# A change to a kernel

A Trainium2 kernel in raw Bass. Each change is traced through the code before it is run; then its result is given, and at the end why.

## The inputs

From the reference program:

~~~python
kernel_name = 'mk_xattn_ffn_d2_seqx_r4_27e445'
~~~

The reference program's inputs, by name, type and shape:

~~~text
x: float32 [4, 512, 256]
ctx_1024: float32 [4, 1601, 256]
mask_Bx1xSxS2_ik1: int32 [4, 1, 512, 1601]
L0_xattn_Wq: float32 [256, 256]
L0_xattn_bq: float32 [256]
L0_xattn_Wk: float32 [256, 256]
L0_xattn_bk: float32 [256]
L0_xattn_Wv: float32 [256, 256]
L0_xattn_bv: float32 [256]
L0_ffn_w_q: float32 [256, 512]
L0_ffn_w_k: float32 [256, 512]
L0_ffn_w_gate: float32 [256, 64]
L0_ffn_value_experts: float32 [8, 8, 256, 64]
L0_ffn_output_experts: float32 [8, 8, 64, 256]
L1_xattn_wq_w: float32 [256, 256]
L1_xattn_wq_b: float32 [256]
L1_xattn_wk_w: float32 [256, 256]
L1_xattn_wk_b: float32 [256]
L1_xattn_wv_w: float32 [256, 256]
L1_xattn_wv_b: float32 [256]
L1_xattn_fo_w: float32 [256, 256]
L1_xattn_fo_b: float32 [256]
L1_ffn_gate_weight: float32 [32, 256]
L1_ffn_gate_up_proj: float32 [32, 384, 256]
L1_ffn_down_proj: float32 [32, 256, 192]
~~~

## The kernel

This version passes the check below. Parts that the changes do not touch are left out, as marked.

~~~python
from contextlib import ExitStack, contextmanager
import numpy as np
import concourse.bass as bass
from concourse import mybir
ALU = mybir.AluOpType
ACT = mybir.ActivationFunctionType
AX_X = mybir.AxisListType.X
F32 = mybir.dt.float32
BF16 = mybir.dt.bfloat16
I32 = mybir.dt.int32
P = 128
NB, S, D = 4, 512, 256
SK = 1601
NT = S // P
NC = D // P
NKT = -(-SK // P)
KW = [min(P, SK - P * i) for i in range(NKT)]
# ... lines 18 to 21 left out
SCALE_A = float(D) ** -0.5
HB, DB, EB = 8, 64, 8
SCALE_B = float(DB) ** -0.5
NJ = EB // 2
HC, DC = 16, 16
SCALE_C = float(D) ** -0.5
# ... lines 28 to 30 left out
TERMS = [(0, 0), (0, 1), (0, 2), (1, 0), (1, 1), (2, 0)]
KROWS = len(TERMS) * DC
MASKED = -1e20
# ... lines 34 to 39 stand in the diff
class Build:
    def __init__(self, nc, ctx):
        self.nc, self.ctx = nc, ctx
        self.sems = []
    def sb(self, ctx, name, shape, dt=F32):
        return ctx.enter_context(self.nc.sbuf_tensor(name, shape, dt))
    def sem(self, name):
        s = self.ctx.enter_context(self.nc.semaphore(name))
        self.sems.append(s)
        return s
# ... lines 50 to 57 left out
class NormSems:
    def __init__(self, k, layer):
        self.stats = k.sem(f"{layer}_stats")
        self.aggr = k.sem(f"{layer}_aggr")
        self.std = k.sem(f"{layer}_std")
        self.rstd = k.sem(f"{layer}_rstd")
        self.normed = k.sem(f"{layer}_normed")
        self.turned = k.sem(f"{layer}_turned")
        self.xT_a = k.sem(f"{layer}_xT_a")
        self.xT_v = k.sem(f"{layer}_xT_v")
def norm_vector(v, k, n, x, xn):
    for t in range(NT):
        v.bn_stats(k.stats[:, t, :], x[:, t, :]).then_inc(n.stats, 1)
    for t in range(NT):
        v.wait_ge(n.stats, t + 1)
        v.bn_aggr(k.mv[:, t, :], k.stats[:, t, :]).then_inc(n.aggr, 1)
    v.wait_ge(n.std, 1)
    v.reciprocal(k.rstd[:, :], k.std[:, :]).then_inc(n.rstd, 1)
    v.wait_ge(n.rstd, 1)
    for t in range(NT):
        v.tensor_scalar(xn[:, t, :], x[:, t, :], k.mv[:, t, 0:1], k.rstd[:, t:t + 1],
                        ALU.subtract, ALU.mult).then_inc(n.normed, 1)
# ... lines 80 to 82 left out
def norm_tensor(pe, k, n, xn):
    for t in range(NT):
        pe.wait_ge(n.normed, t + 1)
        for c in range(NC):
            mm = pe.transpose(k.ps[:, c, t * P:(t + 1) * P], xn[:, t, c * P:(c + 1) * P], k.ident[:, :])
    mm.then_inc(n.turned, 1)
def turned_scalar(act, k, n, xT):
    act.wait_ge(n.turned, 1)
    k.nc.scalar.copy(xT[:, 0, :], k.ps[:, 0, :]).then_inc(n.xT_a, 1)
def turned_vector(v, k, n, xT):
    v.wait_ge(n.turned, 1)
    v.tensor_copy(xT[:, 1, :], k.ps[:, 1, :]).then_inc(n.xT_v, 1)
def turned_wait(eng, n):
    eng.wait_ge(n.xT_a, 1)
    eng.wait_ge(n.xT_v, 1)
# ... lines 98 to 110 stand in the diff
            g.memset(k.sel[:, :, :], 0.0).then_inc(ones_done, 1)
            g.memset(k.onesb[:, :], 1.0).then_inc(ones_done, 1)
            g.memset(k.before[:, :], 0.0).then_inc(ones_done, 1)
            g.wait_ge(ones_done, 6)
            g.affine_select(out=k.before[:, :], in_=k.before[:, :], compare_op=ALU.is_ge, fill=1.0, base=0,
                            pattern=[[-1, P]], channel_multiplier=1).then_inc(sel_done, 1)
            for m in (k.ident, k.identb):
                g.affine_select(out=m[:, :], in_=m[:, :], compare_op=ALU.not_equal, fill=1.0, base=0,
                                pattern=[[-1, P]], channel_multiplier=1).then_inc(sel_done, 1)
            g.affine_select(out=k.causal[:, :], in_=k.causal[:, :], compare_op=ALU.is_ge, fill=MASKED, base=0,
                            pattern=[[-1, P]], channel_multiplier=1).then_inc(sel_done, 1)
            for part in range(3):
                g.wait_ge(sel_done, 4 + part)
                v = k.sel[:, :, :].rearrange("p j (a i) -> p j a i", a=2)
                g.affine_select(out=v, in_=v, compare_op=ALU.not_equal, fill=1.0, base=-EB * part,
                                pattern=[[-2, NJ], [-1, 2], [0, DB]], channel_multiplier=1).then_inc(sel_done, 1)
# ... lines 127 to 140 stand in the diff
        @block.sync
        def _(sp):
            n = 0
            for dst, src in k.weights(A):
# ... lines 145 to 155 stand in the diff
    k.ld_vx, k.ld_ox = k.sem("ld_vx"), k.sem("ld_ox")
    nc, ps = k.nc, k.ps
    n = NormSems(k, "na")
    (ld_x, ld_ctxT, ld_ctx, q_mm, q_ev, qk_mm, qk_ev, kb_mm, kb_ev, s_mm, top, top2, bias, exped, turned,
     pt_v, pt_a, pv_mm, o_ev, f_mm, f_ev, rsum, xb_done) = (
        k.sem("a_" + x) for x in (
# ... lines 162 to 167 stand in the diff
        kb = k.sb(own, "a_kb", [P, NT])
        mx = k.sb(own, "a_mx", [P, 3, NT])
        rs = k.sb(own, "a_rs", [P, 2, NT])
# ... lines 171 to 175 left out
        block = own.enter_context(nc.Block())
        @block.sync
        def _(sp):
            sp.dma_start(k.x[:, :, :], A["x"][bass.ds(b, 1)].rearrange("a (t p) d -> p (a t) d", p=P)).then_inc(ld_x, 16)
            sp.dma_start(ctxT[:, :, :], A["ctxT"][bass.ds(b, 1)].rearrange("a (c p) s -> p (a c) s", p=P)).then_inc(ld_ctxT, 16)
            sp.dma_start(ctxN[:, 0:NKT - 1, :], A["ctx"][bass.ds(b, 1), 0:P * (NKT - 1)].rearrange(
                "a (t p) d -> p (a t) d", p=P)).then_inc(ld_ctx, 16)
            sp.dma_start(ctxN[0:KW[-1], NKT - 1, :], A["ctx"][bass.ds(b, 1), P * (NKT - 1):SK].rearrange(
                "a p d -> p (a d)")).then_inc(ld_ctx, 16)
            for c in range(NC):
                sp.dma_start(k.vxB[:, c], A["B_vx"][c * P:(c + 1) * P].rearrange("p h n -> p h n")).then_inc(k.ld_vx, 16)
            for a in range(2):
                for h in range(0, HB, 4):
                    sp.dma_start(k.oxB[a * DB:(a + 1) * DB, h:h + 4], A["B_ox"][h:h + 4, :, a].rearrange(
                        "h j p n -> p h j n")).then_inc(k.ld_ox, 16)
        @block.gpsimd
        def _(g):
# ... lines 193 to 199 stand in the diff
            turned_wait(pe, n)
            for m in range(NC):
                for c in range(NC):
# ... lines 203 to 216 left out
            def scores(t):
# ... lines 218 to 220 left out
                else:
                    pe.wait_ge(exped, t)
# ... lines 223 to 227 left out
            def turn(t):
                pe.wait_ge(exped, t + 1)
                for g in range(NKC):
# ... lines 231 to 239 left out
                    mm.then_inc(turned, 1)
            def context(t):
# ... lines 242 to 246 left out
                else:
                    pe.wait_ge(o_ev, t)
# ... lines 249 to 253 left out
            def project(t):
                pe.wait_ge(o_ev, t + 1)
# ... lines 256 to 269 left out
        def _(act):
# ... lines 271 to 276 left out
            for i in range(NT + 1):
                if i < NT:
                    act.wait_ge(bias, i + 1)
                    if i >= 2:
                        act.wait_ge(turned, NKC * (i - 1))
                    nc.scalar.activation(prob[:, i % 2, :], ps[:, 0:4, :].rearrange("p a n -> p (a n)")[:, 0:SK],
                                         ACT.Exp, bias=mx[:, 2, i:i + 1], scale=SCALE_A,
                                         accum_out=rs[:, 0, i:i + 1]).then_inc(exped, 1)
                if i >= 1:
                    t = i - 1
                    for g in (1, 3):
                        act.wait_ge(turned, NKC * t + g + 1)
                        w = min(4, NKT - 4 * g)
                        rows = P if w == 4 else KW[-1]
                        nc.scalar.copy(pT[0:rows, 4 * g:4 * g + w, :],
                                       ps[0:rows, 4 + g % 2, 0:w * P].rearrange("p (a n) -> p a n", n=P)).then_inc(pt_a, 1)
                    act.wait_ge(pv_mm, t + 1)
                    nc.scalar.copy(oT[:, :, :].rearrange("p c n -> p (c n)"), ps[:, 6, 0:D]).then_inc(o_ev, 1)
        @block.vector
        def _(v):
            v.wait_ge(ld_x, 16)
# ... lines 298 to 305 left out
            def finish(t):
                v.wait_ge(exped, t + 1)
# ... lines 308 to 311 left out
                v.scalar_tensor_tensor(out=k.x[:, t, :], in0=ps[:, 7, 0:D], scalar=rs[:, 1, t:t + 1],
                                       in1=xb[:, t, :], op0=ALU.mult, op1=ALU.add).then_inc(f_ev, 1)
            for i in range(NT + 2):
                if i < NT:
                    v.wait_ge(s_mm, i + 1)
                    v.tensor_reduce(mx[:, 0, i:i + 1], ps[:, 0:4, :].rearrange("p a n -> p (a n)")[:, 0:SK],
                                    AX_X, ALU.max).then_inc(top, 1)
# ... lines 319 to 331 left out
def attention_b(k, A, b):
    nc, ps = k.nc, k.ps
    n = NormSems(k, "nb")
    (qk_mm, q_ev, k_ev, g_mm, g_exp, g_one, g_sig, g_top, g_eq, g_key, g_first, g_pick, g_gm, val_mm, val_mul,
     val_sum, val_two, s_mm, top, exped, rinv, gp_done, turned, g_turned, ev_a, ev_v, pv_mm, o_ev, sel_mm, out_mm, x_done, zero_q, split) = (
# ... lines 337 to 345 left out
    with ExitStack() as own:
# ... lines 347 to 363 left out
        block = own.enter_context(nc.Block())
        @block.gpsimd
        def _(g):
            g.memset(qz[:, :, :], 0.0).then_inc(zero_q, 1)
            for u in range(HB * NT):
                h, t = u // NT, u % NT
                g.wait_ge(val_sum, u + 1)
                g.tensor_copy(val[:, t, h, 1, :], val[:, t, h, 0, :]).then_inc(val_two, 1)
        @block.tensor
        def _(pe):
# ... lines 374 to 468 left out
        def _(act):
# ... lines 470 to 503 left out
        def _(v):
# ... lines 505 to 515 left out
            wide = [P, NT * HB, EB]
# ... lines 517 to 592 left out
def context_c(k, A, b):
    nc, ps = k.nc, k.ps
    ld_ctxT = [k.sem(f"x_ld_ctxT{i}") for i in range(2)]
    (k_mm, k_ev, v_mm, v_ev, split_k, stored) = (
        k.sem("x_" + x) for x in ("k_mm", "k_ev", "v_mm", "v_ev", "split_k", "stored"))
    with ExitStack() as own:
        kf = k.sb(own, "x_kf", [P, NC, SK])
        k3 = k.sb(own, "x_k3", [P, 2, 3, NC, SK], BF16)
        rest = k.sb(own, "x_rest", [P, 2, SK])
        vf = k.sb(own, "x_vf", [P, 2, NKT, D])
        ctxT = k.sb(own, "x_ctxT", [P, 2, NC, SK])
        block = own.enter_context(nc.Block())
        @block.sync
        def _(sp):
            for r in range(2):
                sp.dma_start(ctxT[:, r], A["ctxT"][bass.ds(2 * b + r, 1)].rearrange("a (c p) s -> p (a c) s", p=P)).then_inc(ld_ctxT[r], 16)
            for r in range(2):
                for m in range(NC):
                    sp.wait_ge(split_k, 4 * (NC * r + m + 1))
                    sp.dma_start(k.k_parts[bass.ds(2 * b + r, 1), :, m * P:(m + 1) * P, :].rearrange("a i p s -> p (a i) s"),
                                 k3[:, r, :, m, :]).then_inc(stored, 16)
                sp.wait_ge(v_ev, NKT * (r + 1))
                sp.dma_start(k.v_all[bass.ds(2 * b + r, 1), :, 0:NKT - 1].rearrange("a p t d -> p (a t) d"),
                             vf[:, r, 0:NKT - 1]).then_inc(stored, 16)
                sp.dma_start(k.v_all[bass.ds(2 * b + r, 1), 0:KW[-1], NKT - 1].rearrange("a p d -> p (a d)"),
                             vf[0:KW[-1], r, NKT - 1]).then_inc(stored, 16)
            sp.wait_ge(stored, 16 * 2 * (NC + 2))
        @block.tensor
        def _(pe):
            for r in range(2):
                pe.wait_ge(ld_ctxT[r], 16)
                for m in range(NC):
                    for i in range(NKC):
                        if r + m:
                            pe.wait_ge(k_ev, NKC * (NC * r + m - 1) + i + 1)
                        for c in range(NC):
                            mm = pe.matmul(ps[:, i, 0:KC[i]], k.wkC[:, c, m * P:(m + 1) * P],
                                           ctxT[:, r, c, i * BANK:i * BANK + KC[i]], start=c == 0, stop=c == NC - 1)
                        mm.then_inc(k_mm, 1)
                for i in range(NKT):
                    n = NKT * r + i
                    if n >= 4:
                        pe.wait_ge(v_ev, n - 3)
                    for c in range(NC):
                        mm = pe.matmul(ps[0:KW[i], 4 + n % 4, 0:D], ctxT[:, r, c, i * P:i * P + KW[i]], k.wvC[:, c, :],
                                       start=c == 0, stop=c == NC - 1)
                    mm.then_inc(v_mm, 1)
        @block.scalar
        def _(act):
            for r in range(2):
                for m in range(NC):
                    if r:
                        act.wait_ge(split_k, 4 * (m + 1) - 2)
                    for i in range(NKC):
                        act.wait_ge(k_mm, NKC * (NC * r + m) + i + 1)
                        nc.scalar.activation(kf[:, m, i * BANK:i * BANK + KC[i]], ps[:, i, 0:KC[i]], ACT.Identity,
                                             bias=k.bkC[:, m:m + 1]).then_inc(k_ev, 1)
        @block.vector
        def _(v):
            at = 0
            for r in range(2):
                for m in range(NC):
                    v.wait_ge(k_ev, NKC * (NC * r + m + 1))
                    if at >= 8:
                        v.wait_ge(split_k, at - 4)
                    at = split3(v, split_k, at, kf[:, m, :], [k3[:, r, i, m, :] for i in range(3)], rest[:, m % 2, :])
                for i in range(NKT):
                    n = NKT * r + i
                    v.wait_ge(v_mm, n + 1)
                    v.tensor_tensor(vf[0:KW[i], r, i, :], ps[0:KW[i], 4 + n % 4, 0:D], k.bvC[0:KW[i], :], ALU.add).then_inc(v_ev, 1)
def attention_c(k, A, b):
    nc, ps = k.nc, k.ps
    n = NormSems(k, "nc")
    ld_maskN = [k.sem(f"c_ld_maskN{i}") for i in range(2)]
    ld_maskT = [k.sem(f"c_ld_maskT{i}") for i in range(2)]
    (ld_v, v_ev, q_mm, q_ev, split_q, stored, biasN, biasT, tail) = (
        k.sem("c_" + x) for x in ("ld_v", "v_ev", "q_mm", "q_ev", "split_q", "stored", "biasN", "biasT", "tail"))
    ld_k = [k.sem(f"d_ld_k{i}") for i in range(NS)]
    ld_q = [k.sem(f"d_ld_q{i}") for i in range(NS)]
    (ld_m, mx_mm, mx_v, neg, split_m, m_turned, m_row, s_mm, exped, pv_mm, acc_ev, acc_turned, o_rec,
     o_nat, o_turned, oT_a, oT_v, f_mm, f_ev, xb_done, saved, ones) = (
        k.sem("d_" + x) for x in (
# ... lines 675 to 677 left out
    with ExitStack() as own:
# ... lines 679 to 685 left out
        acc = k.sb(own, "d_acc", [P, S])
# ... lines 687 to 696 left out
        qf, rest = oT, oN[:, :, :].rearrange("p t d -> p (t d)").rearrange("p (c s) -> p c s", c=NC)
        vf = prob[:, :, :, :].rearrange("p a h s -> p (a h s)")[:, 0:NKT * D].rearrange("p (t d) -> p t d", d=D)
        block = own.enter_context(nc.Block())
# ... lines 700 to 705 left out
        def _(sp):
# ... lines 707 to 715 left out
            sp.wait_ge(stored, 16)
            load_maskN(1)
            sp.dma_start(vf[:, 0:NKT - 1, :], k.v_all[bass.ds(b, 1), :, 0:NKT - 1, :].rearrange("a p t d -> p (a t) d")).then_inc(ld_v, 16)
            sp.dma_start(vf[0:KW[-1], NKT - 1, :], k.v_all[bass.ds(b, 1), 0:KW[-1], NKT - 1, :].rearrange("a p d -> p (a d)")).then_inc(ld_v, 16)
# ... lines 720 to 722 left out
            for j, (i, w) in enumerate(pairs):
                if j >= 2:
                    sp.wait_ge(biasT, j - 1)
                rows = KW[i + w - 1]
# ... lines 727 to 731 left out
            for g in range(NG):
# ... lines 733 to 736 left out
                if g >= 1 and g + NS - 1 < NG:
                    sp.wait_ge(s_mm, 2 * NKT * g)
# ... lines 739 to 745 stand in the diff
            for i in range(NS):
                g.memset(kS[KROWS:KROWS + 3, i, :, :].rearrange("p h s -> p (h s)").bitcast(F32), TWO_ONES).then_inc(ones, 1)
            g.wait_ge(ones, NS)
            g.tensor_tensor(xb[:, :, :], k.x[:, :, :], k.boC[:, :].unsqueeze(1).to_broadcast([P, NT, D]),
                            ALU.add).then_inc(xb_done, 1)
            g.memset(vaug[:, :, :, DC:DC + 1], 1.0).then_inc(tail, 1)
            g.memset(vaug[:, :, :, DC + 1:VW], 0.0).then_inc(tail, 1)
            for j, (i, w) in enumerate(pairs):
                g.wait_ge(ld_maskT[j % 2], 16 * (j // 2 + 1))
                g.tensor_scalar(maskT[0:KW[i], i:i + w, :], rawT[0:KW[i], j % 2, 0:w, :], 0.0, MASKED, ALU.is_equal,
                                ALU.mult).then_inc(biasT, 1)
        @block.tensor
        def _(pe):
# ... lines 759 to 776 left out
            def scores(g, i, a, between):
# ... lines 778 to 783 left out
                if g + i >= 1:
                    pe.wait_ge(exped, 2 * (NKT * g + i) - 1 + a)
# ... lines 786 to 793 left out
            def values(g, i, between):
                w = KW[i]
                pe.wait_ge(exped, 2 * (NKT * g + i) + 2)
# ... lines 797 to 842 left out
            for t in range(NT):
                if t == 0:
                    pe.wait_ge(exped, 2 * NKT * NG)
# ... lines 846 to 859 left out
        def _(act):
# ... lines 861 to 867 left out
            act.dma_start(k.q_parts.rearrange("i (c p) s -> p i c s", p=P), q3[:, :, :, :]).then_inc(stored, 16)
            act.wait_ge(stored, 16)
# ... lines 870 to 875 left out
            for g in range(NG):
                for i in range(NKT):
                    w = KW[i]
                    for a in range(2):
# ... lines 880 to 882 left out
                        nc.scalar.activation(prob[0:w, i % 2, 2 * a:2 * a + 2, :], ps[0:w, 2 * a:2 * a + 2, :],
                                             ACT.Exp, scale=SCALE_C).then_inc(exped, 1)
# ... lines 885 to 887 left out
                nc.scalar.copy(acc[:, :], ps[:, 4, :]).then_inc(acc_ev, 1)
# ... lines 889 to 891 left out
        def _(v):
            def maxima(g):
                for u in range(NU):
# ... lines 895 to 900 left out
                    v.tensor_tensor_reduce(bank, bank, maskN[:, t, i * BANK:i * BANK + KC[i]], 1.0, -3.0e38,
                                           ALU.add, ALU.max, mp[:, t, h, i:i + 1]).then_inc(mx_v, 1)
# ... lines 903 to 916 left out
            def outputs(g):
# ... lines 918 to 921 left out
                v.tensor_tensor(oN[:, :, GH * DC * g:GH * DC * (g + 1)].rearrange("p t (h c) -> p t h c", h=GH),
                                o[:, :, :, 0:DC], rec[:, :, :].unsqueeze(3).to_broadcast([P, NT, GH, DC]),
                                ALU.mult).then_inc(o_nat, 1)
            norm_vector(v, k, n, k.x, k.xn)
            turned_vector(v, k, n, k.xT)
            def bias(t):
                v.wait_ge(ld_maskN[t % 2], 16 * (t // 2 + 1))
                v.tensor_scalar(maskN[:, t, :], rawN[:, t % 2, :], 0.0, MASKED, ALU.is_equal,
                                ALU.mult).then_inc(biasN, 1)
# ... lines 931 to 944 left out
            v.tensor_copy(oT[:, 1, :], ps[:, 1, :]).then_inc(oT_v, 1)
            v.wait_ge(xb_done, 1)
# ... lines 947 to 988 stand in the diff
                                   stop=t == NT and i == NT - 1)
                if t < NT:
                    mm = pe.matmul(ps[:, 3, t * ED:(t + 1) * ED], k.before[:, :], selb[:, t, :], start=t == 0, stop=True)
            mm.then_inc(counted, 1)
        @block.scalar
        def _(act):
            norm_scalar(act, k, n)
# ... lines 996 to 1004 stand in the diff
            lps = ps[:, 2, 0:NT * ED].rearrange("p (t e) -> p t e", e=ED)
            v.tensor_reduce(lmax[:, :], lps, AX_X, ALU.max).then_inc(l_top, 1)
            v.wait_ge(l_top, 1)
            v.tensor_tensor(logit[:, :, :], lps, lmax[:, :].unsqueeze(2).to_broadcast(wide), ALU.subtract).then_inc(l_sub, 1)
            v.wait_ge(exped, 1)
            for t in range(NT):
                v.max(best[:, t, :], e[:, t, :]).then_inc(top8, 1)
            for t in range(NT):
# ... lines 1013 to 1099 stand in the diff
                pe.wait_ge(ld[e % NE], 48 * (e // NE + 1))
                if e >= 2:
                    pe.wait_ge(bT_ev, e - 1)
                for c in range(NC):
                    for s in range(2):
                        mm = pe.transpose(ps[:, e % 2, c * CAP + s * P:c * CAP + (s + 1) * P],
                                          buf[:, e % NE, s, c * P:(c + 1) * P], k.ident[:, :])
                mm.then_inc(turned, 1)
# ... lines 1108 to 1114 stand in the diff
                                       down[:, e % NE, j, :], start=j == 0, stop=j == 1)
                mm.then_inc(d_mm, 1)
            turn(0)
            for e in range(ED):
                if e + 1 < ED:
                    turn(e + 1)
                pe.wait_ge(bT_ev, e + 1)
                if e >= 2:
                    pe.wait_ge(h_done, e - 1)
                for part, done in ((0, g_mm), (1, u_mm)):
                    for j in range(2):
                        for c in range(NC):
                            mm = pe.matmul(ps[0:FH, 2 + 2 * part + e % 2, j * CAP:(j + 1) * CAP],
                                           up[:, e % NE, c, part * FD + j * FH:part * FD + (j + 1) * FH],
                                           bT[:, e % 2, c, :], start=c == 0, stop=c == NC - 1)
                    mm.then_inc(done, 1)
                if e >= 1:
                    out_of(e - 1)
# ... lines 1133 to 1169 stand in the diff
                if e >= 2:
                    v.wait_ge(d_mm, e - 1)
                v.tensor_tensor(hT[:, e % 2].rearrange("p c s -> p (c s)"), sg[:, e % 2].rearrange("p c s -> p (c s)"),
                                ps[0:FH, 4 + e % 2, :], ALU.mult).then_inc(h_done, 1)
# ... lines 1174 to 1230 stand in the diff
        def sb(name, shape, dt=F32):
            return self.sb(ctx, name, shape, dt)
        def dram(name, shape, dt):
            return nc.dram_tensor(name, shape, dt, kind="Internal").ap()
        self.ps = ctx.enter_context(nc.psum_tensor("ps", [P, 8, BANK], F32))
# ... lines 1236 to 1238 left out
        self.sel = sb("sel", [P, NJ, P], BF16)
# ... lines 1240 to 1246 left out
        self.xn = sb("xn", [P, NT, D])
        self.xT = sb("xT", [P, NC, S])
# ... lines 1249 to 1252 left out
        self.wqB, self.wkB = (sb(x, [P, NC, HB * DB]) for x in ("wqB", "wkB"))
        self.wgB = sb("wgB", [P, NC, HB * EB])
        self.wqC, self.wkC, self.wvC, self.woC = (sb(x, [P, NC, D]) for x in ("wqC", "wkC", "wvC", "woC"))
# ... lines 1256 to 1276 stand in the diff
                         (self.wvC, "C_wv"), (self.woC, "C_wo"), (self.wgD, "D_wg")):
            yield dst[:, :, :], A[src].rearrange("(c p) n -> p c n", p=P)
        for dst, src in ((self.bqA, "A_bq"), (self.bkA, "A_bk"), (self.bqC, "C_bq"), (self.bkC, "C_bk")):
            yield dst[:, :], A[src]
        for dst, src in ((self.bvA, "A_bv"), (self.bvC, "C_bv"), (self.boC, "C_bo")):
            yield dst[:, :], A[src].partition_broadcast(P)
def program(nc, A, out):
    with ExitStack() as whole:
        k = Row(nc, whole)
        with k.semaphores():
            setup(k, A)
        with nc.Fori(0, NB // 2) as b:
            with k.semaphores():
                context_c(k, A, b)
        with nc.Fori(0, NB) as b:
            with k.semaphores(), ExitStack() as second:
                k.vxB = k.sb(second, "vxB", [P, NC, HB, EB * DB])
                k.oxB = k.sb(second, "oxB", [P, HB, NJ, D])
                attention_a(k, A, b)
# ... lines 1296 to 1305 stand in the diff
    vx, ox = _np.asarray(i["L0_ffn_value_experts"]), _np.asarray(i["L0_ffn_output_experts"])
    ctx, mask = _np.asarray(i["ctx_1024"]), _np.asarray(i["mask_Bx1xSxS2_ik1"])[:, 0]
    T = lambda x: _np.asarray(x).T
    cols = lambda x: _np.asarray(x).reshape(-1, 128).T
    a = {
        "x": i["x"], "ctx": ctx, "ctxT": ctx.transpose(0, 2, 1), "mask": mask, "maskT": mask.transpose(0, 2, 1),
# ... lines 1312 to 1324 left out
def kernel(**inputs):
# ... lines 1326 to 1328 left out
    arrays, A = {}, {}
    for name, a in layouts(inputs).items():
        arrays[f"in_{name}"] = a
        A[name] = nc.dram_tensor(f"in_{name}", a.shape, mybir.dt.from_np(a.dtype), kind="ExternalInput").ap()
# ... lines 1333 to 1336 left out
~~~

## The check

Each version is built for the chip and then run in the instruction-level simulator with its race detector on. The run must end, and the outputs must be finite and agree with the reference within bounds. A version can fail by a data race, a semaphore race, a deadlock, NaN or inf, wrong values, a read of memory that it has not written, or a refusal by the build. The simulator fills memory that was never written with NaN and refuses most reads of bytes that still belong to an earlier tile.

## Change 1, to the kernel above

~~~diff
--- before.py
+++ after.py
@@ -34,6 +34,9 @@
 ED, KD = 32, 8
 CAP, FD = 256, 192
 NSLOT = ED * CAP
+NTOK = NB * S
+WEIGHT, TOKEN = D, D + ED
+ROW = TOKEN + 1
 NE = 6
 ZFILL = NSLOT // S
 TWO_ONES = float(np.array(0x3F803F80, np.uint32).view(np.float32))
@@ -98,13 +101,23 @@
 def setup(k, A):
     nc = k.nc
     ones_done, sel_done, loaded, eps_done = (k.sem(x) for x in ("set_zero", "set_sel", "set_weights", "set_eps"))
-    zeros_done = k.sem("set_zeros")
+    zeros_done, numbered = k.sem("set_zeros"), k.sem("set_numbers")
     with nc.Block(no_gpsimd_drain=True) as block:
         @block.gpsimd
         def _(g):
-            g.wait_ge(zeros_done, 2)
+            number = k.xr[:, :, TOKEN:ROW].bitcast(I32)
+            for half in range(2):
+                g.iota(number[half * P // 2:(half + 1) * P // 2], pattern=[[1, NT], [0, 1]], base=NTOK,
+                       channel_multiplier=NT).then_inc(numbered, 1)
+                g.wait_ge(numbered, half + 1)
+            g.iota(k.token[:, :], pattern=[[P, NT]], base=0, channel_multiplier=1).then_inc(numbered, 1)
+            g.wait_ge(numbered, 3)
+            g.wait_ge(zeros_done, 1)
             for i in range(ZFILL):
-                g.dma_start(k.table_in.rearrange("(i p t) d -> i p t d", i=ZFILL, p=P)[i], k.xr[:, :, :]).then_inc(k.scattered, 16)
+                g.dma_start(k.table.rearrange("(i p t) d -> i p (t d)", i=ZFILL, p=P)[i],
+                            k.xr[:, :, :].rearrange("p t d -> p (t d)")).then_inc(k.scattered, 16)
+            g.dma_start(k.total[NTOK:NTOK + CAP, :].rearrange("(t p) d -> p t d", p=P),
+                        k.xr[:, 0:CAP // P, 0:D]).then_inc(k.scattered, 16)
             g.memset(k.ident[:, :], 0.0).then_inc(ones_done, 1)
             g.memset(k.identb[:, :], 0.0).then_inc(ones_done, 1)
             g.memset(k.causal[:, :], 0.0).then_inc(ones_done, 1)
@@ -127,14 +140,13 @@
             g.wait_ge(sel_done, 7)
         @block.vector
         def _(v):
-            v.memset(k.xr[:, :, :], 0.0).then_inc(zeros_done, 1)
-            v.memset(k.slot[:, :], NSLOT).then_inc(zeros_done, 1)
+            v.memset(k.xr[:, :, 0:TOKEN], 0.0).then_inc(zeros_done, 1)
+            v.memset(k.chosen[:, :, :], 0.0).then_inc(eps_done, 1)
+            v.memset(k.place[:, :, :], 0.0).then_inc(eps_done, 1)
             v.memset(k.eps[:, :], EPS).then_inc(eps_done, 1)
             for e in range(EB):
                 v.memset(k.desc[:, e:e + 1], float(EB - e)).then_inc(eps_done, 1)
             v.memset(k.gp[:, :, :], 0.0).then_inc(eps_done, 1)
-            for i in range(KD):
-                v.memset(k.number[:, i:i + 1], float(i + 1)).then_inc(eps_done, 1)
             for e in range(ED):
                 v.memset(k.base[:, e:e + 1], float(CAP * e - NSLOT)).then_inc(eps_done, 1)
             v.memset(k.carry[:, :], 0.0).then_inc(eps_done, 1)
@@ -145,11 +157,44 @@
                 sp.dma_start(dst, src).then_inc(loaded, 16)
                 n += 1
             sp.wait_ge(loaded, 16 * n)
-def scatter_rows(g, k):
+class Slots:
+    def __init__(self, k, own, name):
+        self.step = k.sem(f"{name}_step")
+        self.c = [k.sb(own, f"{name}_c{i}", [P, NT, ED]) for i in range(2)]
+        self.hot = k.sb(own, f"{name}_hot", [P, NT, KD, ED])
+        self.prod = k.sb(own, f"{name}_prod", [P, NT, KD, ED])
+def scatter_rows(g, k, u):
+    n = 0
+    def step(instruction):
+        nonlocal n
+        instruction.then_inc(u.step, 1)
+        n += 1
+    a, z, s = k.chosen, u.c[0], 1
+    while s < ED:
+        step(g.tensor_tensor(z[:, :, s:], a[:, :, s:], a[:, :, 0:ED - s], ALU.add))
+        step(g.tensor_copy(z[:, :, 0:s], a[:, :, 0:s]))
+        g.wait_ge(u.step, n)
+        a, z, s = z, (u.c[1] if z is u.c[0] else u.c[0]), 2 * s
+    step(g.tensor_tensor(z[:, :, :], a[:, :, :], k.chosen[:, :, :], ALU.mult))
+    g.wait_ge(u.step, n)
+    four = [P, NT, KD, ED]
+    for i in range(KD):
+        step(g.tensor_scalar(u.hot[:, :, i, :], z[:, :, :], float(i + 1), None, ALU.is_equal))
+    g.wait_ge(u.step, n)
+    step(g.tensor_tensor(u.prod[:, :, :, :], u.hot[:, :, :, :], k.place[:, :, :].unsqueeze(2).to_broadcast(four),
+                         ALU.mult))
+    g.wait_ge(u.step, n)
+    w = ED
+    while w > 1:
+        w //= 2
+        step(g.tensor_tensor(u.prod[:, :, :, 0:w], u.prod[:, :, :, 0:w], u.prod[:, :, :, w:2 * w], ALU.add))
+        g.wait_ge(u.step, n)
+    step(g.tensor_scalar(k.slot[:, :].rearrange("p (t k) -> p t k", k=KD), u.prod[:, :, :, 0], float(NSLOT), None, ALU.add))
+    g.wait_ge(u.step, n)
     for t in range(NT):
         for i in range(KD):
             j = t * KD + i
-            g.indirect_dma_start(out=k.table_in[:, :], out_offset=bass.IndirectOffsetOnAxis(
+            g.indirect_dma_start(out=k.table[:, :], out_offset=bass.IndirectOffsetOnAxis(
                 ap=k.slot[:, j:j + 1], axis=0), in_=k.xr[:, t, :], in_offset=None,
                 bounds_check=NSLOT - 1, oob_is_err=False).then_inc(k.scattered, 16)
 def attention_a(k, A, b):
@@ -162,6 +207,7 @@
             "ld_x", "ld_ctxT", "ld_ctx", "q_mm", "q_ev", "qk_mm", "qk_ev", "kb_mm", "kb_ev", "s_mm", "top", "top2",
             "bias", "exp", "turned", "pt_v", "pt_a", "pv_mm", "o_ev", "f_mm", "f_ev", "rsum", "xb"))
     with ExitStack() as own:
+        slots = Slots(k, own, "a_slots")
         ctxN = k.sb(own, "ctxN", [P, NKT, D])
         qT = k.sb(own, "a_qT", [P, NC, S])
         qk = k.sb(own, "a_qk", [P, NC, S])
@@ -193,7 +239,7 @@
             g.wait_ge(ld_x, 16)
             g.tensor_tensor(xb[:, :, :], k.x[:, :, :], k.bvA[:, :].unsqueeze(1).to_broadcast([P, NT, D]),
                             ALU.add).then_inc(xb_done, 1)
-            scatter_rows(g, k)
+            scatter_rows(g, k, slots)
         @block.tensor
         def _(pe):
             norm_tensor(pe, k, n, k.xn)
@@ -739,7 +785,8 @@
                     load_k(g + NS - 1)
                     load_q(sp, g + NS - 1)
             sp.wait_ge(f_ev, NT)
-            sp.dma_start(k.x_mid[bass.ds(b, 1)].rearrange("a (t p) d -> p (a t) d", p=P), k.x[:, :, :]).then_inc(saved, 16)
+            sp.dma_start(k.total[0:NTOK].rearrange("(b t p) d -> b p t d", b=NB, p=P)[bass.ds(b, 1)].rearrange(
+                "a p t d -> p (a t) d"), k.x[:, :, :]).then_inc(saved, 16)
             sp.wait_ge(saved, 16)
         @block.gpsimd
         def _(g):
@@ -947,42 +994,37 @@
             for t in range(NT):
                 v.wait_ge(f_mm, t + 1)
                 v.tensor_tensor(k.x[:, t, :], ps[:, 2 + t % 2, 0:D], xb[:, t, :], ALU.add).then_inc(f_ev, 1)
-def route(k, A, b):
+def route(k, A):
     nc, ps = k.nc, k.ps
     n = NormSems(k, "nd")
-    (l_mm, l_top, l_sub, exped, top8, out8, picked, den, rden, weight, step, counted, slotted, saved) = (
+    (l_mm, l_top, l_sub, exped, top8, out8, picked, den, rden, weight, counted, placed, carried, filled, shifted,
+     token, moved) = (
         k.sem("r_" + x) for x in (
-            "l_mm", "l_top", "l_sub", "exp", "top8", "out8", "picked", "den", "rden", "weight", "step", "counted",
-            "slotted", "saved"))
+            "l_mm", "l_top", "l_sub", "exp", "top8", "out8", "picked", "den", "rden", "weight", "counted",
+            "placed", "carried", "filled", "shifted", "token", "moved"))
     with ExitStack() as own:
         logit = k.sb(own, "r_logit", [P, NT, ED])
         lmax = k.sb(own, "r_lmax", [P, NT])
         e = k.sb(own, "r_e", [P, NT, ED])
         best = k.sb(own, "r_best", [P, NT, KD])
         rest = k.sb(own, "r_rest", [P, NT, ED])
-        sel = k.sb(own, "r_sel", [P, NT, ED])
         selb = k.sb(own, "r_selb", [P, NT, ED], BF16)
         dn = k.sb(own, "r_dn", [P, 2, NT])
-        w = k.sb(own, "r_w", [P, NT, ED])
-        c0 = k.sb(own, "r_c0", [P, NT, ED])
-        c1 = k.sb(own, "r_c1", [P, NT, ED])
         ok = k.sb(own, "r_ok", [P, NT, ED])
         pos = k.sb(own, "r_pos", [P, NT, ED])
-        hot = k.sb(own, "r_hot", [P, NT, KD, ED])
-        prod = k.sb(own, "r_prod", [P, NT, KD, ED])
-        slotf = k.sb(own, "r_slotf", [P, NT * KD])
-        wk = k.sb(own, "r_wk", [P, NT * KD])
+        far = k.sb(own, "r_far", [P, NT, ED])
         block = own.enter_context(nc.Block())
+        xn = k.xr[:, :, 0:D]
         @block.tensor
         def _(pe):
-            norm_tensor(pe, k, n, k.xr)
+            norm_tensor(pe, k, n, xn)
             turned_wait(pe, n)
             for t in range(NT):
                 for c in range(NC):
                     mm = pe.matmul(ps[:, 2, t * ED:(t + 1) * ED], k.xT[:, c, t * P:(t + 1) * P], k.wgD[:, c, :],
                                    start=c == 0, stop=c == NC - 1)
             mm.then_inc(l_mm, 1)
-            pe.wait_ge(picked, 2)
+            pe.wait_ge(picked, 1)
             for t in range(NT + 1):
                 for i in range(min(t, NT)):
                     mm = pe.matmul(ps[:, 3, t * ED:(t + 1) * ED], k.onesb[:, :], selb[:, i, :], start=i == 0,
@@ -996,9 +1038,14 @@
             turned_scalar(act, k, n, k.xT)
             act.wait_ge(l_sub, 1)
             nc.scalar.activation(e[:, :, :], logit[:, :, :], ACT.Exp).then_inc(exped, 1)
+        @block.gpsimd
+        def _(g):
+            g.tensor_copy(k.xr[:, :, TOKEN].bitcast(I32), k.token[:, :]).then_inc(token, 1)
+            g.wait_ge(token, 1)
+            g.tensor_scalar(k.token[:, :], k.token[:, :], float(S), None, ALU.add).then_inc(moved, 1)
         @block.vector
         def _(v):
-            norm_vector(v, k, n, k.x, k.xr)
+            norm_vector(v, k, n, k.x, xn)
             turned_vector(v, k, n, k.xT)
             wide = [P, NT, ED]
             v.wait_ge(l_mm, 1)
@@ -1013,87 +1060,67 @@
                 v.wait_ge(top8, t + 1)
                 v.match_replace(rest[:, t, :], best[:, t, :], e[:, t, :], -1.0).then_inc(out8, 1)
             v.wait_ge(out8, NT)
-            v.tensor_scalar(sel[:, :, :], rest[:, :, :], 0.0, None, ALU.is_lt).then_inc(picked, 1)
             v.tensor_scalar(selb[:, :, :], rest[:, :, :], 0.0, None, ALU.is_lt).then_inc(picked, 1)
+            v.tensor_scalar(k.chosen[:, :, :], rest[:, :, :], 0.0, None, ALU.is_lt).then_inc(picked, 1)
             v.tensor_reduce(dn[:, 0, :], best[:, :, :], AX_X, ALU.add).then_inc(den, 1)
             v.wait_ge(den, 1)
             v.reciprocal(dn[:, 1, :], dn[:, 0, :]).then_inc(rden, 1)
             v.wait_ge(rden, 1)
-            v.tensor_tensor(w[:, :, :], e[:, :, :], dn[:, 1, :].unsqueeze(2).to_broadcast(wide), ALU.mult).then_inc(weight, 1)
-            v.wait_ge(picked, 1)
-            a, z, s, m = sel, c0, 1, 0
-            while s < ED:
-                v.tensor_tensor(z[:, :, s:], a[:, :, s:], a[:, :, 0:ED - s], ALU.add).then_inc(step, 1)
-                v.tensor_copy(z[:, :, 0:s], a[:, :, 0:s]).then_inc(step, 1)
-                m += 2
-                v.wait_ge(step, m)
-                a, z, s = z, (c1 if z is c0 else c0), 2 * s
-            v.tensor_tensor(z[:, :, :], a[:, :, :], sel[:, :, :], ALU.mult).then_inc(step, 1)
-            v.wait_ge(step, m + 1)
-            four = [P, NT, KD, ED]
-            v.tensor_tensor(hot[:, :, :, :], z[:, :, :].unsqueeze(2).to_broadcast(four),
-                            k.number[:, :].unsqueeze(1).unsqueeze(3).to_broadcast(four), ALU.is_equal).then_inc(step, 1)
+            v.tensor_tensor(k.xr[:, :, WEIGHT:TOKEN], e[:, :, :], dn[:, 1, :].unsqueeze(2).to_broadcast(wide),
+                            ALU.mult).then_inc(weight, 1)
             v.wait_ge(counted, 1)
             pps = ps[:, 3, 0:NT * ED].rearrange("p (t e) -> p t e", e=ED)
-            v.tensor_tensor(pos[:, :, :], pps, k.carry[:, :].unsqueeze(1).to_broadcast(wide), ALU.add).then_inc(step, 1)
-            v.wait_ge(step, m + 3)
-            v.tensor_tensor(k.carry[:, :], k.carry[:, :], ps[:, 3, NT * ED:(NT + 1) * ED], ALU.add).then_inc(step, 1)
-            v.tensor_scalar(ok[:, :, :], pos[:, :, :], float(CAP), None, ALU.is_lt).then_inc(step, 1)
-            v.tensor_tensor(c0[:, :, :] if z is not c0 else c1[:, :, :], pos[:, :, :],
-                            k.base[:, :].unsqueeze(1).to_broadcast(wide), ALU.add).then_inc(step, 1)
-            y = c0 if z is not c0 else c1
-            v.wait_ge(step, m + 6)
-            v.tensor_tensor(pos[:, :, :], y[:, :, :], ok[:, :, :], ALU.mult).then_inc(step, 1)
-            v.wait_ge(step, m + 7)
-            v.tensor_scalar(y[:, :, :], pos[:, :, :], float(NSLOT), None, ALU.add).then_inc(step, 1)
-            v.wait_ge(step, m + 8)
-            v.tensor_tensor(prod[:, :, :, :], hot[:, :, :, :], y[:, :, :].unsqueeze(2).to_broadcast(four),
-                            ALU.mult).then_inc(step, 1)
-            v.wait_ge(step, m + 9)
-            v.tensor_reduce(slotf[:, :], prod[:, :, :, :].rearrange("p t k e -> p (t k) e"), AX_X, ALU.add).then_inc(step, 1)
-            v.wait_ge(step, m + 10)
-            v.tensor_copy(k.slot[:, :], slotf[:, :]).then_inc(slotted, 1)
-            v.tensor_tensor(prod[:, :, :, :], hot[:, :, :, :], w[:, :, :].unsqueeze(2).to_broadcast(four),
-                            ALU.mult).then_inc(step, 1)
-            v.wait_ge(step, m + 11)
-            v.tensor_reduce(wk[:, :], prod[:, :, :, :].rearrange("p t k e -> p (t k) e"), AX_X, ALU.add).then_inc(slotted, 1)
-        @block.sync
-        def _(sp):
-            sp.wait_ge(slotted, 2)
-            sp.dma_start(k.slots[bass.ds(b, 1)].rearrange("a p j -> p (a j)"), k.slot[:, :]).then_inc(saved, 16)
-            sp.dma_start(k.choice_w[bass.ds(b, 1)].rearrange("a p j -> p (a j)"), wk[:, :]).then_inc(saved, 16)
-            sp.wait_ge(saved, 32)
-def experts(k, A):
+            v.tensor_tensor(pos[:, :, :], pps, k.carry[:, :].unsqueeze(1).to_broadcast(wide), ALU.add).then_inc(placed, 1)
+            v.wait_ge(placed, 1)
+            v.tensor_tensor(k.carry[:, :], k.carry[:, :], ps[:, 3, NT * ED:(NT + 1) * ED], ALU.add).then_inc(carried, 1)
+            v.tensor_scalar(ok[:, :, :], pos[:, :, :], float(CAP), None, ALU.is_lt).then_inc(filled, 1)
+            v.tensor_tensor(far[:, :, :], pos[:, :, :], k.base[:, :].unsqueeze(1).to_broadcast(wide),
+                            ALU.add).then_inc(shifted, 1)
+            v.wait_ge(filled, 1)
+            v.wait_ge(shifted, 1)
+            v.tensor_tensor(k.place[:, :, :], far[:, :, :], ok[:, :, :], ALU.mult).then_inc(placed, 1)
+def experts(k, A, out):
     nc, ps = k.nc, k.ps
     ld = [k.sem(f"e_ld{i}") for i in range(NE)]
-    (turned, bT_ev, g_mm, u_mm, silu, h_done, d_mm, o_ev, zero_row, zero_stored) = (
-        k.sem("e_" + x) for x in ("turned", "bT_ev", "g_mm", "u_mm", "silu", "h", "d_mm", "o_ev", "zero_row", "zero_stored"))
-    stored = [k.sem(f"e_stored{i}") for i in range(2)]
+    (turned, bT_ev, g_mm, u_mm, silu, h_done, d_mm, o_ev, copied) = (
+        k.sem("e_" + x) for x in ("turned", "bT_ev", "g_mm", "u_mm", "silu", "h", "d_mm", "o_ev", "copied"))
     FH = FD // 2
     with ExitStack() as own:
         up = k.sb(own, "e_up", [P, NE, NC, 2 * FD])
         down = k.sb(own, "e_down", [FH, NE, 2, D])
-        buf = k.sb(own, "e_buf", [P, NE, 2, D])
+        buf = k.sb(own, "e_buf", [P, NE, 2, ROW])
         bT = k.sb(own, "e_bT", [P, 2, NC, CAP])
         sg = k.sb(own, "e_sg", [FH, 2, 2, CAP])
         hT = k.sb(own, "e_hT", [FH, 2, 2, CAP])
         o = k.sb(own, "e_o", [P, 2, 2, D])
-        zrow = k.sb(own, "e_zrow", [1, D])
+        slots = Slots(k, own, "e_slots")
         block = own.enter_context(nc.Block())
         @block.gpsimd
         def _(g):
-            scatter_rows(g, k)
+            scatter_rows(g, k, slots)
+            for e in range(ED):
+                g.wait_ge(o_ev, 2 * (e + 1))
+                if e >= 1:
+                    g.wait_ge(k.added, 32 * e)
+                for s in range(2):
+                    g.indirect_dma_start(out=k.total[:, :], out_offset=bass.IndirectOffsetOnAxis(
+                        ap=buf[:, e % NE, s, TOKEN:ROW].bitcast(I32), axis=0), in_=o[:, e % 2, s, :], in_offset=None,
+                        bounds_check=NTOK + CAP - 1, oob_is_err=True, compute_op=ALU.add).then_inc(k.added, 16)
         @block.sync
         def _(sp):
             for e in range(ED):
                 if e >= NE:
                     sp.wait_ge(d_mm, e - NE + 1)
+                    sp.wait_ge(k.added, 32 * (e - NE + 1))
                 i = e % NE
                 sp.dma_start(up[:, i], A["D_up"][e]).then_inc(ld[i], 16)
                 sp.dma_start(down[:, i], A["D_down"][e]).then_inc(ld[i], 16)
                 if e == 0:
-                    sp.wait_ge(k.scattered, 16 * ZFILL + 16 * NT * KD * (NB + 1))
-                sp.dma_start(buf[:, i], k.table_in[e * CAP:(e + 1) * CAP].rearrange("(p s) d -> p s d", p=P)).then_inc(ld[i], 16)
+                    sp.wait_ge(k.scattered, 16 * (ZFILL + 1) + 16 * NT * KD * (NB + 1))
+                sp.dma_start(buf[:, i], k.table[e * CAP:(e + 1) * CAP].rearrange("(p s) d -> p s d", p=P)).then_inc(ld[i], 16)
+            sp.wait_ge(k.added, 32 * ED)
+            sp.dma_start(out.rearrange("b s d -> (b s) d"), k.total[0:NTOK, :]).then_inc(copied, 16)
+            sp.wait_ge(copied, 16)
         @block.tensor
         def _(pe):
             def turn(e):
@@ -1108,7 +1135,7 @@
             def out_of(e):
                 pe.wait_ge(h_done, e + 1)
                 if e >= 2:
-                    pe.wait_ge(o_ev, e - 1)
+                    pe.wait_ge(o_ev, 2 * (e - 1))
                 for s in range(2):
                     for j in range(2):
                         mm = pe.matmul(ps[:, 6 + e % 2, s * D:(s + 1) * D], hT[:, e % 2, j, s * P:(s + 1) * P],
@@ -1133,37 +1160,25 @@
             out_of(ED - 1)
         @block.scalar
         def _(act):
-            act.wait_ge(zero_row, 1)
-            act.dma_start(k.table_out[NSLOT:NSLOT + 1, :], zrow[:, :]).then_inc(zero_stored, 16)
-            def store(e):
-                act.wait_ge(o_ev, e + 1)
-                act.dma_start(k.table_out[e * CAP:(e + 1) * CAP].rearrange("(p s) d -> p s d", p=P),
-                              o[:, e % 2]).then_inc(stored[e % 2], 16)
             for e in range(ED):
                 act.wait_ge(turned, e + 1)
                 if e >= 2:
                     act.wait_ge(u_mm, e - 1)
                 nc.scalar.copy(bT[:, e % 2].rearrange("p c s -> p (c s)"), ps[:, e % 2, :]).then_inc(bT_ev, 1)
-                if e >= 2:
-                    store(e - 2)
                 act.wait_ge(g_mm, e + 1)
                 if e >= 2:
                     act.wait_ge(h_done, e - 1)
                 nc.scalar.activation(sg[:, e % 2].rearrange("p c s -> p (c s)"), ps[0:FH, 2 + e % 2, :],
                                      ACT.Silu).then_inc(silu, 1)
-            store(ED - 2)
-            store(ED - 1)
-            for i in range(2):
-                act.wait_ge(stored[i], 16 * (ED // 2))
-            act.wait_ge(zero_stored, 16)
         @block.vector
         def _(v):
-            v.memset(zrow[:, :], 0.0).then_inc(zero_row, 1)
             def read_out(e):
                 v.wait_ge(d_mm, e + 1)
                 if e >= 2:
-                    v.wait_ge(stored[e % 2], 16 * (e // 2))
-                v.tensor_copy(o[:, e % 2].rearrange("p s d -> p (s d)"), ps[:, 6 + e % 2, :]).then_inc(o_ev, 1)
+                    v.wait_ge(k.added, 32 * (e - 1))
+                for s in range(2):
+                    v.tensor_scalar(o[:, e % 2, s, :], ps[:, 6 + e % 2, s * D:(s + 1) * D],
+                                    buf[:, e % NE, s, WEIGHT + e:WEIGHT + e + 1], None, ALU.mult).then_inc(o_ev, 1)
             for e in range(ED):
                 v.wait_ge(silu, e + 1)
                 v.wait_ge(u_mm, e + 1)
@@ -1174,57 +1189,6 @@
                 if e >= 1:
                     read_out(e - 1)
             read_out(ED - 1)
-def combine(k, out):
-    nc = k.nc
-    NTT = NB * NT
-    ld_x = [k.sem(f"g_x{i}") for i in range(2)]
-    stored = [k.sem(f"g_out{i}") for i in range(2)]
-    ld_w, acc = k.sem("g_ld_w"), k.sem("g_acc")
-    with ExitStack() as own:
-        slot = k.sb(own, "g_slot", [P, NB, NT * KD], I32)
-        wk = k.sb(own, "g_wk", [P, NB, NT * KD])
-        rows = k.sb(own, "g_rows", [P, 2, KD, D])
-        x = k.sb(own, "g_x", [P, 2, D])
-        block = own.enter_context(nc.Block())
-        xt = k.x_mid.rearrange("b (t p) d -> (b t) p d", p=P)
-        ot = out.rearrange("b (t p) d -> (b t) p d", p=P)
-        @block.sync
-        def _(sp):
-            sp.dma_start(slot[:, :, :], k.slots.rearrange("b p j -> p b j")).then_inc(ld_w, 16)
-            sp.dma_start(wk[:, :, :], k.choice_w.rearrange("b p j -> p b j")).then_inc(ld_w, 16)
-            for t in range(NTT + 1):
-                if t < NTT:
-                    if t >= 2:
-                        sp.wait_ge(stored[t % 2], 16 * (t // 2))
-                    sp.dma_start(x[:, t % 2, :], xt[t]).then_inc(ld_x[t % 2], 16)
-                if t >= 1:
-                    sp.wait_ge(acc, KD * t)
-                    sp.dma_start(ot[t - 1], x[:, (t - 1) % 2, :]).then_inc(stored[(t - 1) % 2], 16)
-            for i in range(2):
-                sp.wait_ge(stored[i], 16 * (NTT // 2))
-        @block.gpsimd
-        def _(g):
-            g.wait_ge(ld_w, 32)
-            for t in range(NTT):
-                if t >= 2:
-                    g.wait_ge(acc, KD * (t - 1))
-                for i in range(KD):
-                    j = (t % NT) * KD + i
-                    g.indirect_dma_start(out=rows[:, t % 2, i, :], out_offset=None, in_=k.table_out[:, :],
-                                         in_offset=bass.IndirectOffsetOnAxis(ap=slot[:, t // NT, j:j + 1], axis=0),
-                                         bounds_check=NSLOT, oob_is_err=False).then_inc(k.gathered[t % 2], 16)
-        @block.vector
-        def _(v):
-            v.wait_ge(ld_w, 32)
-            for t in range(NTT):
-                v.wait_ge(ld_x[t % 2], 16 * (t // 2 + 1))
-                v.wait_ge(k.gathered[t % 2], 16 * KD * (t // 2 + 1))
-                for i in range(KD):
-                    j = (t % NT) * KD + i
-                    if i:
-                        v.wait_ge(acc, KD * t + i)
-                    v.scalar_tensor_tensor(out=x[:, t % 2, :], in0=rows[:, t % 2, i, :], scalar=wk[:, t // NT, j:j + 1],
-                                           in1=x[:, t % 2, :], op0=ALU.mult, op1=ALU.add).then_inc(acc, 1)
 class Row(Build):
     def __init__(self, nc, ctx):
         super().__init__(nc, ctx)
@@ -1256,21 +1220,20 @@
         self.q_parts = dram("q_parts", [3, D, S], BF16)
         self.k_parts = dram("k_parts", [NB, 3, D, SK], BF16)
         self.v_all = dram("v_all", [NB, P, NKT, D], F32)
-        self.x_mid = dram("x_mid", [NB, S, D], F32)
-        self.table_in = dram("table_in", [NSLOT, D], F32)
-        self.table_out = dram("table_out", [NSLOT + 1, D], F32)
-        self.slots = dram("slots", [NB, P, NT * KD], I32)
-        self.choice_w = dram("choice_w", [NB, P, NT * KD], F32)
+        self.total = dram("total", [NTOK + CAP, D], F32)
+        self.table = dram("table", [NSLOT, ROW], F32)
         self.onesb = sb("onesb", [P, P], BF16)
         self.before = sb("before", [P, P], BF16)
-        self.number = sb("number", [P, KD])
         self.base = sb("base", [P, ED])
         self.carry = sb("carry", [P, ED])
         self.wgD = sb("wgD", [P, NC, ED])
-        self.xr = sb("xr", [P, NT, D])
+        self.xr = sb("xr", [P, NT, ROW])
+        self.chosen = sb("chosen", [P, NT, ED])
+        self.place = sb("place", [P, NT, ED])
         self.slot = sb("slot", [P, NT * KD], I32)
+        self.token = sb("token", [P, NT], I32)
         self.scattered = ctx.enter_context(nc.semaphore("scattered"))
-        self.gathered = [ctx.enter_context(nc.semaphore(f"gathered{i}")) for i in range(2)]
+        self.added = ctx.enter_context(nc.semaphore("added"))
     def weights(self, A):
         for dst, src in ((self.wqA, "A_wq"), (self.wkTA, "A_wkT"), (self.wvA, "A_wv"), (self.wqB, "B_wq"),
                          (self.wkB, "B_wk"), (self.wgB, "B_wg"), (self.wqC, "C_wq"), (self.wkC, "C_wk"),
@@ -1296,10 +1259,9 @@
                 attention_b(k, A, b)
             with k.semaphores():
                 attention_c(k, A, b)
-                route(k, A, b)
+                route(k, A)
         with k.semaphores():
-            experts(k, A)
-            combine(k, out)
+            experts(k, A, out)
 def layouts(i):
     import numpy as _np
     c = _np.ascontiguousarray
~~~

### Trace

1. Hunks, in order.
- Constants: NTOK = 2048, WEIGHT = 256, TOKEN = 288, ROW = 289.
- `setup`: two iotas into column 288 of `k.xr`, one into `k.token`, `zeros_done` awaited at 1, 16 fills of `k.table`, one fill of the tail of `k.total`; new memsets of `chosen` and `place`.
- `Slots` and `scatter_rows`: slot arithmetic moves to GpSimd, semaphore `step`.
- `attention_a`: allocates `Slots`. `attention_c`: stores `k.x` into `k.total`.
- `route`: writes weights, token numbers, `chosen` and `place`; the slot arithmetic and the stores leave.
- `experts`: rows of 289, weighted read-out, accumulating scatter into `k.total`, final copy to `out`. `combine` goes.
- `Row`: new buffers and semaphore `added`.

2. Setup: is `k.xr` fully written before the fills? Vector writes columns 0..287 and raises `zeros_done` to 1. The iotas write column 288 for partitions 0–63 and 64–127, raising `numbered` to 2, and the fills follow `g.wait_ge(numbered, 3)` and `g.wait_ge(zeros_done, 1)`. The two engines touch disjoint bytes. `eps_done` gains increments, but no printed line waits on it.

3. Padding numbers. Row i*512 + p*4 + t of the table gets number 2048 + 4*(p mod 64) + t. Expert 2i owns p = 0..63 and expert 2i+1 owns p = 64..127, so each expert's 256 rows carry 2048..2303, each once. The tail of `total` has exactly those 256 rows, zeroed from `k.xr[:, 0:2, 0:D]`: 2 × 128 rows. No repeated index arises within one expert.

4. `scatter_rows`, prefix sum. s = 1, 2, 4, 8, 16 writes c0, c1, c0, c1, c0; afterwards a = c0 and z = c1. Each round ends in `g.wait_ge(u.step, n)` with n = 2, 4, 6, 8, 10. The product into c1 reads c0; c1's last reader was round five, already awaited. Chosen experts then carry ranks 1..8, and eight comparisons fill `hot`. The halving w = 16, 8, 4, 2, 1 reads [w, 2w) and writes [0, w), with a wait after every step. Column 0 holds the one selected `place`, and adding 8192 gives the slot, exact in fp32. Operands are SBUF only, so GpSimd may touch them.

5. First trip, b = 0: `chosen` and `place` are zero, so every slot is 8192, beyond NSLOT-1, and with `oob_is_err=False` nothing is scattered. Trip b = 1 scatters row 0; `experts` scatters row 3. Five calls of 32 DMAs plus 17 fills give 16*17 + 16*160 = 2832, which is what sp waits for. The count agrees.

6. Can `route` overwrite `k.xr` while scatters from it still run? The removed code had no printed wait on `scattered` in `route` either. The scatter now starts after the slot arithmetic, but still in `attention_a`, with the ends of blocks A, B and C before `route`. Those use the draining `nc.Block()`; only `setup` passes `no_gpsimd_drain=True`. The implementation of the drain is not printed, and the spot is not made weaker here: the same queue and the same block issue the DMAs. `k.slot` is rewritten only in a later such block.

7. `route`. PE waits for `picked` 1, and `selb` is now the first increment on Vector, so the operand read is the one signalled. `chosen` is read only in a later block. `place` needs `far` and `ok`; both are awaited through `filled` and `shifted`. `pos` is awaited through `placed` 1; `carry` is read by the `pos` add before its rewrite, behind that same wait. With ok = 1, place = pos + 256e - 8192; with ok = 0 it is 0 and the slot goes out of bounds, the former rule.

8. Weights: `e * (1/den)` for all 32 experts is stored in columns 256..287. A table row for expert e uses column WEIGHT + e, the weight of that choice; a padding row holds 0. `rden` is awaited before the multiply. Are the numbers right? `token[p,t]` = 128t + p, copied as int32, then 512 is added after `g.wait_ge(token, 1)`. Scattered row `k.xr[:, t, :]` is sequence position 128t + p, and `total` is stored as `(b t p)`. These match for b = 0..3. GpSimd's column 288 is disjoint from Vector's 0..287.

9. `experts`, first trips. Expert 0: sp loads `buf` after 2832, transposes and matmuls follow, then `read_out(0)` makes two instructions and `o_ev` = 2. GpSimd waits 2 and issues two adds. Expert 1: GpSimd waits `o_ev` 4 and `added` 32. So only one expert's two adds are ever in flight, and their row numbers are distinct by step 3 and by one choice per token and expert. Accumulates on the same token from different experts are therefore ordered by completion, as the Trainium skill page on DMA demands for accumulating DMAs. `added` at 32e cannot be met by a partial mix, because e's adds are not issued before 32e is full.

10. Buffer reuse. `read_out(2)` waits `added` 32, so `o[0]` has been read by expert 0's adds. PE's `out_of(2)` waits `o_ev` 2, both reads of bank 6. For e = 6, sp waits `d_mm` 1 and `added` 32: the weights were read before `o_ev` and the offsets before the adds completed. Last: `added` 1024 before the copy to `out`, then `copied` 16.

11. Does that form a cycle? For middle e = 10, sp needs `added` 160, that is experts 0–4, whose loads went out long before. Vector at e = 10 runs `read_out(9)`, needing `added` 256 (experts 0–7), whose `o_ev` came from earlier Vector work. GpSimd depends on `o_ev` only. No cycle closes.

12. Removed waits: the store and `zero_row` waits go with their DMAs and buffers. The tail of `total` was zeroed under `scattered`, which sp awaits before `buf` and hence before every add. Rows 0..2047 are stored under `saved` in earlier blocks. Accumulation is issued from GpSimd, the only queue the DMA page allows it on.

13. Space: `Slots` adds 1024 + 4096 + 4096 = 9216 bytes in `attention_a`; permanent buffers grow by about 1.5 KiB. The full totals are in omitted lines and cannot be formed.

14. Forecast: no fault is found. The riskiest new access is the accumulate into `k.total`, closed by `g.wait_ge(k.added, 32 * e)` and the distinct padding numbers. What remains is unseen space and builder checks.

Verdict before the run: it passes the check (chance of passing: 80 in 100).

### Result

The version passed the check.

## Why change 1 passed

A near version failed with a data race:

~~~text
RaceCondition: Serialization hazard (Pool instruction with Q7 core 0 writing SBUF partitions 64-79 then Pool instruction with Q7 core 4 writing SBUF partitions 64-79): the earlier instruction is Pool instruction #7 and engine Pool is only synchronized with Pool instructions through #4 when the current instruction issues; two Q7 cores both reading, or both writing, the same 16 SBUF partitions at the same time can corrupt data and hang the Pool engine (seen on trn2 hardware). Make the Pool engine wait for the earlier instruction's completion before it issues the current one.
Earlier instruction:
[cut]
~~~

From that version to this one:

~~~diff
--- before.py
+++ after.py
@@ -110,7 +110,8 @@
                 g.iota(number[half * P // 2:(half + 1) * P // 2], pattern=[[1, NT], [0, 1]], base=NTOK,
                        channel_multiplier=NT).then_inc(numbered, 1)
+                g.wait_ge(numbered, half + 1)
             g.iota(k.token[:, :], pattern=[[P, NT]], base=0, channel_multiplier=1).then_inc(numbered, 1)
+            g.wait_ge(numbered, 3)
             g.wait_ge(zeros_done, 1)
-            g.wait_ge(numbered, 3)
             for i in range(ZFILL):
                 g.dma_start(k.table.rearrange("(i p t) d -> i p (t d)", i=ZFILL, p=P)[i],
~~~

The easiest place to break is the run of three iotas at the head of the `setup` Pool block. The second half writes `number[64:128]`, so its Q7 cores count from partition 64 and its core 0 serves partitions 64-79. The next iota writes `k.token` on all 128 partitions, where core 4 serves 64-79. The buffers differ, but the partitions are the same.

The near version had no wait inside the `half` loop. Its message names core 0 then core 4, both writing partitions 64-79, with the earlier instruction Pool #7 and Pool synchronized only through #4. The later one is likely the `k.token` iota, since no id is printed for it.

In the passing version `g.wait_ge(numbered, half + 1)` at half = 1 waits for 2 before that iota issues. The same line at half = 0 separates 0-63 from 64-127, which share no partition. Moving `g.wait_ge(numbered, 3)` ahead of `zeros_done` matters less: in both orders the two waits precede the fills.

The rule comes from the message: two Q7 cores must not both write the same 16 partitions unordered. The Trainium skill's GPSIMD page supports it by saying that consecutive Pool instructions are no barrier between cores. The passing version on a chip is not run.

The trace in hindsight. The outcome was right, but the trace never tested the hazard that the near version hit. Step 2 asked only about bytes and the fills; it cited 0–63 and 64–127 without asking which core serves them in the next iota.

Steps 3, 9 and 10 closed the accumulate correctly.

Step 2 is false in "`eps_done` gains increments": two memsets are added and KD = 8 are removed, so it loses six. Step 11 is false in "GpSimd depends on `o_ev` only": it also has `g.wait_ge(k.added, 32 * e)` and the `u.step` waits. No cycle follows from either.

Step 6 rested on an unprinted drain and on the older code; step 13 rested on omitted allocations. The pass settles both for the simulator and build only.

To carry over. When neighbouring GpSimd compute instructions start at different partitions, work out which Q7 core serves each group of 16 in both, and look for a completion wait between them even if they touch different buffers.
